# A change to a kernel

A Trainium2 kernel in raw Bass. Each change is traced through the code before it is run; then its result is given, and at the end why.

## The inputs

From the reference program:

~~~python
kernel_name = 'mk_metaformer_d2_conv_nhwc256_r4_8f92ba'
~~~

The reference program's inputs, by name, type and shape:

~~~text
x: float32 [4, 16, 16, 64]
L0_conv_Wq: float32 [64, 64]
L0_conv_Wk: float32 [64, 64]
L0_conv_Wv: float32 [64, 64]
L0_conv_w_lr: float32 [64]
L0_conv_w_forget: float32 [64]
L0_conv_w_eta: float32 [64]
L0_conv_w1_0: float32 [64, 128]
L0_conv_w2_0: float32 [128, 64]
L0_conv_w1_1: float32 [64, 128]
L0_conv_w2_1: float32 [128, 64]
L0_ffn_Wr: float32 [64, 8]
L0_ffn_br: float32 [8]
L0_ffn_ln_g: float32 [8, 64]
L0_ffn_ln_b: float32 [8, 64]
L0_ffn_W1: float32 [8, 64, 256]
L0_ffn_b1: float32 [8, 256]
L0_ffn_W2: float32 [8, 256, 64]
L0_ffn_b2: float32 [8, 64]
L1_conv_w1: float32 [1, 1, 64, 16]
L1_conv_b1: float32 [1, 1, 1, 16]
L1_conv_w2: float32 [3, 3, 64, 16]
L1_conv_b2: float32 [1, 1, 1, 16]
L1_conv_w3: float32 [1, 1, 64, 1]
L1_conv_b3: float32 [1, 1, 1, 1]
L1_ffn_U_i: float32 [64, 64]
L1_ffn_V_i: float32 [64, 64]
L1_ffn_b_i: float32 [64]
L1_ffn_U_f: float32 [64, 64]
L1_ffn_V_f: float32 [64, 64]
L1_ffn_b_f: float32 [64]
L1_ffn_U_c: float32 [64, 64]
L1_ffn_V_c: float32 [64, 64]
L1_ffn_b_c: float32 [64]
L1_ffn_U_o: float32 [64, 64]
L1_ffn_V_o: float32 [64, 64]
L1_ffn_b_o: float32 [64]
~~~

## The kernel

This version passes the check below. Parts that the changes do not touch are left out, as marked.

~~~python
from contextlib import ExitStack
import concourse.bass as bass
from concourse import mybir
import numpy as np
F32 = mybir.dt.float32
ALU = mybir.AluOpType
ACT = mybir.ActivationFunctionType
AX = mybir.AxisListType.X
B, T, C, D = 4, 16, 16, 64
DE = 128
NTOK = B * T * C
NT = NTOK // 128
E, H, HC = 8, 256, 2
W = 16
S = W * W
PADW = W + 2
KAPPA = 0.044715
RT2PI = float(np.sqrt(2.0 / np.pi))
LSTM_UN = 32
FILL, FILL_N = 4, 512
AFTER = (10, 10, 10, 4, 0)
BUSY = (12, 1, 2, 1, 2, 2, 6, 2, 3, 1, 0, 0)
MEM_UN = 4
TP = T + MEM_UN
def wide(ap, n):
    return bass.AP(ap.tensor, ap.offset, [*ap.ap, [0, n]])
def mid(ap, n):
    return bass.AP(ap.tensor, ap.offset, [ap.ap[0], [0, n], *ap.ap[1:]])
def build(nc, i_, out):
    with ExitStack() as ctx:
        def sb(name, shape):
            return ctx.enter_context(nc.sbuf_tensor(name, shape, F32))
        names = {}
        def sem(name):
            if name not in names:
                names[name] = ctx.enter_context(nc.semaphore(name))
            return names[name]
        bk = ctx.enter_context(nc.psum_tensor("bk", [128, 8, 512], F32))
        ident = sb("ident", [128, 128])
        wqkv = sb("wqkv", [128, 3 * D])
        wgate = sb("wgate", [128, 3])
# ... lines 42 to 48 left out
        w1 = sb("w1", [D + 1, E, H])
        w1g = sb("w1g", [128, E, H])
        w2 = sb("w2", [128, E, HC, D])
        b2 = sb("b2", [E, D])
        c1p = sb("c1p", [D + 1, 4, D + 1])
        c1last = sb("c1last", [D + 1, D + 1])
# ... lines 55 to 61 left out
        xs = sb("xs", [128, NT, D])
# ... lines 63 to 79 left out
        KK = sb("KK", [128, NT, 2 * D])
        QV = sb("QV", [128, NT, 2 * D])
# ... lines 82 to 89 left out
        def part(base, n, k):
            return mem[:, base:base + n * k].rearrange("p (n k) -> p n k", n=n)
        WB = B * 2 * DE
        P = part(0, B, 2 * DE)
        M = part(WB, B, 2 * DE)
        Me = part(2 * WB, B, 2 * DE)
        Pf = part(3 * WB, B, 2 * DE)
        Q = part(4 * WB, B, 2 * DE)
# ... lines 98 to 118 left out
        FW = sb("FW", [128, 2 * DE])
        g0F = KK[:, :, :].rearrange("p n c -> p (n c)")
        g1F = QV[:, :, :].rearrange("p n c -> p (n c)")
        h1F = qksq[:, :, :].rearrange("p n c -> p (n c)")
        XT = KK
        x2A = sb("x2A", [128, NTOK])
        t1T = sb("t1T", [128, NTOK])
        L = sb("L", [128, NT, E])
        L2 = sb("L2", [128, NT, E])
        eq = sb("eq", [128, NT, E])
        cum = sb("cum", [128, NT, E])
        pick1 = sb("pick1", [128, NT, E])
        pick2 = sb("pick2", [128, NT, E])
        m1 = sb("m1", [128, NT])
        m2 = sb("m2", [128, NT])
        md = sb("md", [128, NT])
        p1 = sb("p1", [128, NT])
        p2 = sb("p2", [128, NT])
        W8 = sb("W8", [128, NT, E])
        W8T = sb("W8T", [E, NTOK])
        hT = sb("hT", [128, E, HC, NTOK // 2])
        yw = [sb(f"yw{n}", [128, E, D]) for n in range(2)]
        ysum = sb("ysum", [128, NT, D])
        c1a = sb("c1a", [D + 1, D + 1])
        c1b = sb("c1b", [D + 1, D + 1])
        xcT = x2A[0:D + 1]
        img = [sb(f"img{n}", [128, PADW, PADW]) for n in range(2)]
        zim = [sb(f"zim{n}", [128, PADW, PADW]) for n in range(2)]
        rz = [sb(f"rz{n}", [128, S]) for n in range(2)]
        sc0 = sb("sc0", [128, NT, D + 1])
        b3n = sb("b3n", [128, 1])
        A3 = part(3 * WB - NT * D, NT, D)
        scanned = part(3 * WB, NT, D + 1)
        prod = part(4 * WB, NT, D + 1)
        t3T = part(0, S + 2 * LSTM_UN, B)[0:D + 1]
        hring = sb("hring", [D + 1, LSTM_UN, B])
        hist = part((S + 2 * LSTM_UN) * B, S + LSTM_UN, B)[0:D]
        lvh = sb("lvh", [D + 1, 3, D])
        gp = sb("gp", [D, B, 3])
        og = sb("og", [D, B])
        cs = [sb(f"cs{n}", [D, B, 3]) for n in range(2)]
        warm = sb("warm", [1, 2])
        idle = ctx.enter_context(nc.sbuf_tensor("idle", [128, 128 + FILL_N], mybir.dt.bfloat16))
        def inner(t):
            return t[:, 1:1 + W, 1:1 + W]
        block = ctx.enter_context(nc.Block())
        @block.sync
        def _(sp):
            sp.dma_start(xs[:, :, :], i_["x"]).then_inc(sem("ld_x"), 16)
            for dst, key, s in ((ident[:, :], "ident", "ld_id"), (wqkv[:, :], "wqkv", "ld_a"), (wgate[:, :], "wgate", "ld_a"),
                                (gaff[:, :], "gaff", "ld_g"), (gsel[:, :, :], "gsel", "ld_g"), (memw[:, :], "memw", "ld_m"),
                                (lng[:, :], "lng", "ld_w1"), (lnb[:, :], "lnb", "ld_w1"), (w1[:, :, :], "w1", "ld_w1"),
                                (w2[:, :, :, :], "w2", "ld_w2"), (b2[:, :], "b2", "ld_w2"),
                                (wr[D:128, :], "wr", "ld_r"), (br[:, :], "br", "ld_r"), (notfirst[:, :], "notfirst", "ld_r"),
                                (c1p[:, :, :], "c1p", "ld_c1"), (c1last[:, :], "c1last", "ld_c1"),
# ... lines 174 to 177 left out
            sp.wait_ge(sem("x_done"), 1)
            sp.dma_start(out, xs[:, :, :]).then_inc(sem("stored"), 16)
            sp.wait_ge(sem("stored"), 16)
        @block.gpsimd
        def _(pool):
            nc.gpsimd.memset(idle[:, :], 0.0)
            nc.gpsimd.memset(xnT[:, :], 0.0).then_inc(sem("idle"), 1)
            for t in (*kcur, h1T, dT, dh1T):
                nc.gpsimd.memset(t[:, :, :], 0.0)
# ... lines 187 to 193 left out
            for t in (*img, *zim):
                nc.gpsimd.memset(t[:, :, :], 0.0)
            nc.gpsimd.memset(qq[:, :], 0.0)
            nc.gpsimd.memset(warm[:, :], 0.0).then_inc(sem("cleared"), 1)
            def prefetch(t, n):
                nc.gpsimd.tensor_copy(kcur[n][:, :, 0:C], kview(kk, t))
                nc.gpsimd.tensor_copy(vcur[n][:, :, :], kview(vT, t))
                nc.gpsimd.tensor_copy(gcur[n][:, :, :], gates[:, :, :, bass.ds(t, 1)].rearrange("p g b o -> p g (b o)"))
                nc.gpsimd.tensor_copy(lrcur[n][:, :], lrtok[:, bass.ds(t, 1)]).then_inc(sem("pre"), 1)
            def kview(tile, t, lo=0):
                return tile[lo:128, :, bass.ds(t * C, C)]
            pool.wait_ge(sem("cleared"), 1)
            pool.wait_ge(sem("gates"), 5)
            pool.wait_ge(sem("kkT_a"), 2)
            pool.wait_ge(sem("kkT_v"), 2)
            prefetch(0, 0)
            with nc.gpsimd.Fori(0, T, MEM_UN) as i:
                for u in range(MEM_UN):
                    t = i + u
                    n = u % 2
                    pool.wait_ge(sem("pre"), t + 1)
                    pool.wait_ge(sem("m_new"), t + 1)
                    nc.gpsimd.tensor_tensor(Me[:, :, :], M[:, :, :], wide(gcur[n][:, 0, :], 2 * DE), ALU.mult)
                    nc.gpsimd.tensor_tensor(Pf[:, :, :], P[:, :, :], wide(gcur[n][:, 1, :], 2 * DE),
                                            ALU.mult).then_inc(sem("decayed"), 1)
                    pool.wait_ge(sem("decayed"), t + 1)
                    nc.gpsimd.tensor_tensor(Q[:, :, :], Pf[:, :, :], Me[:, :, :], ALU.add).then_inc(sem("Q"), 1)
                    prefetch(t + 1, 1 - n)
            pool.wait_ge(sem("pre"), T + 1)
            nc.gpsimd.memset(h1F[0:D, :], 0.0).then_inc(sem("h1F_zeros"), 1)
            nc.gpsimd.memset(w1g[:, :, :], 0.0)
            nc.gpsimd.memset(x2A[:, :], 0.0).then_inc(sem("zeros"), 1)
            pool.wait_ge(sem("zeros"), 1)
            pool.wait_ge(sem("ld_w1"), 48)
            nc.gpsimd.tensor_tensor(w1g[0:D, :, :], w1[0:D, :, :], wide(lng[:, :], H), ALU.mult).then_inc(sem("w1g"), 1)
            HU = LSTM_UN // 2
            nc.gpsimd.memset(hring[:, :, :], 0.0).then_inc(sem("h_saved"), HU + 1)
            with nc.gpsimd.Fori(0, S, LSTM_UN) as i:
                for u in (0, HU):
                    pool.wait_ge(sem("h_new"), i + (u + HU + 1))
                    nc.gpsimd.tensor_copy(hist[:, bass.ds(i + u, HU), :], hring[0:D, u:u + HU, :]).then_inc(sem("h_saved"), HU)
        @block.tensor
        def _(pe):
            up = ident[64:128, 64:128]
            def busy(count, bank):
                for _ in range(count):
                    nc.tensor.matmul(bk[:, bank, 0:512], idle[:, 0:128], idle[:, 128:128 + 512], start=True, stop=True)
            def keep_busy(place, bank):
                for _ in range(BUSY[place]):
                    nc.tensor.matmul(bk[:, bank, 0:256], idle[:, 0:128], idle[:, 128:128 + 256], start=True, stop=True)
            pe.wait_ge(sem("idle"), 1)
            busy(AFTER[2], 7)
            pe.wait_ge(sem("ld_id"), 16)
            pe.wait_ge(sem("ln"), 1)
            for n in range(NT):
                ins = nc.tensor.transpose(bk[0:D, n // 4, (n % 4) * 128:(n % 4 + 1) * 128], xn[:, n, :], ident[:, :])
                if n % 4 == 3:
                    ins.then_inc(sem("xnT_ps"), 1)
# ... lines 252 to 261 left out
            busy(AFTER[3], 0)
            pe.wait_ge(sem("KK"), 1)
            for n in range(NT):
                ins = nc.tensor.transpose(bk[:, n // 4, (n % 4) * 128:(n % 4 + 1) * 128], KK[:, n, :], ident[:, :])
            ins.then_inc(sem("kkT_ps"), 1)
            pe.wait_ge(sem("QV"), 2)
            for n in range(NT):
                ins = nc.tensor.transpose(bk[:, 4 + n // 4, (n % 4) * 128:(n % 4 + 1) * 128], QV[:, n, :], ident[:, :])
# ... lines 270 to 277 left out
            with nc.tensor.Fori(0, T, MEM_UN) as i:
                for u in range(MEM_UN):
# ... lines 280 to 289 left out
                    nc.tensor.transpose(bk[:, 2, 448:448 + D], kc[0:D, :, :].rearrange("p b c -> p (b c)"),
                                        ident[0:D, 0:D]).then_inc(sem("ktok_ps"), 1)
                    keep_busy(1, 0)
                    pe.wait_ge(sem("g0tok"), t1)
                    nc.tensor.transpose(bk[:, 0, 0:128], g0tok[:, :], ident[:, :]).then_inc(sem("g0T_ps"), 1)
                    for b in range(B):
                        ins = nc.tensor.transpose(bk[:, 3, 256 + b * D:256 + (b + 1) * D], P[D:128, b, 0:DE], up)
# ... lines 297 to 319 left out
                    pe.wait_ge(sem("g1tok"), t1)
                    nc.tensor.transpose(bk[:, 1, 128:256], g1tok[:, :], ident[:, :]).then_inc(sem("g1T_ps"), 1)
                    for b in range(B):
                        ins = nc.tensor.transpose(bk[0:D, 6, b * DE:(b + 1) * DE], P[:, b, DE:DE + D], ident[:, :])
# ... lines 324 to 344 left out
                    def grad21(b):
                        r = slice(32 * b, 32 * b + C)
                        nc.tensor.matmul(bk[:, 4 + b, 192:256], g1tok[r, :], dtok[r, :], start=True, stop=True)
                    grad21(0)
                    pe.wait_ge(sem("da1tok"), t1)
                    nc.tensor.transpose(bk[:, 1, 256:384], da1tok[:, :], ident[:, :]).then_inc(sem("da1T_ps"), 1)
                    grad21(1)
                    grad21(2)
# ... lines 353 to 396 left out
            for n in range(NT):
                if n % 4 == 0:
                    pe.wait_ge(sem("f_g1"), n // 4 + 1)
                nc.tensor.matmul(bk[:, n // 4, (n % 4) * D:(n % 4 + 1) * D], g1F[:, n * 128:(n + 1) * 128], FW[:, DE + D:2 * DE],
                                 start=True, stop=False)
                ins = nc.tensor.matmul(bk[:, n // 4, (n % 4) * D:(n % 4 + 1) * D], h1F[:, n * 128:(n + 1) * 128], ident[:, 64:128],
                                       start=False, stop=True)
                if n % 4 == 3:
                    ins.then_inc(sem("f_y"), 1)
            pe.wait_ge(sem("ld_c1"), 32)
            nc.tensor.matmul(bk[0:D + 1, 2, 0:D + 1], c1p[:, 2, :], c1last[:, :], start=True, stop=True).then_inc(sem("c1_ps"), 1)
# ... lines 408 to 413 left out
            nc.tensor.matmul(bk[0:D + 1, 3, 0:D + 1], c1p[:, 1, :], c1a[:, :], start=True, stop=True).then_inc(sem("c1_ps"), 1)
            pe.wait_ge(sem("c1"), 2)
            nc.tensor.matmul(bk[0:D + 1, 2, 0:D + 1], c1p[:, 0, :], c1b[:, :], start=True, stop=True).then_inc(sem("c1_ps"), 1)
            pe.wait_ge(sem("c1"), 3)
            busy(AFTER[1], 7)
            pe.wait_ge(sem("XT"), 1)
            for n in range(NT):
                ins = nc.tensor.transpose(bk[:, 2 + n // 4, (n % 4) * 128:(n % 4 + 1) * 128], XT[:, n, :], ident[:, :])
                if n % 4 == 3:
                    ins.then_inc(sem("XT_ps"), 1)
            pe.wait_ge(sem("ld_r"), 48)
            pe.wait_ge(sem("t1T"), 2)
            for n in range(NT):
                ins = nc.tensor.matmul(bk[:, 0, n * E:(n + 1) * E], t1T[64:128, n * 128:(n + 1) * 128], wr[64:128, :],
                                       start=True, stop=True)
            ins.then_inc(sem("logit_ps"), 1)
            pe.wait_ge(sem("x2A"), 3)
            pe.wait_ge(sem("ld_w2"), 32)
            def up_proj(hf):
                for e in range(E):
                    for c in range(HC):
                        k = hf * E * HC + e * HC + c
                        if k >= 4:
                            pe.wait_ge(sem("hT"), k - 3)
                        nc.tensor.matmul(bk[:, 4 + k % 4, :], w1g[:, e, c * 128:(c + 1) * 128],
                                         x2A[:, hf * 512:(hf + 1) * 512], start=True, stop=True).then_inc(sem("hid_ps"), 1)
            def down_proj(hf):
                pe.wait_ge(sem("hT"), (hf + 1) * E * HC)
                for j in range(4):
                    n = hf * 4 + j
                    if n >= 2:
                        pe.wait_ge(sem("yw"), n - 1)
                    for e in range(E):
                        for c in range(HC):
                            ins = nc.tensor.matmul(bk[:, 2 + n % 2, e * D:(e + 1) * D], hT[:, e, c, j * 128:(j + 1) * 128],
                                                   w2[:, e, c, :], start=(c == 0), stop=(c == HC - 1))
                    ins.then_inc(sem("y_ps"), 1)
            up_proj(0)
            pe.wait_ge(sem("W8"), 1)
            for n in range(NT):
                ins = nc.tensor.transpose(bk[0:E, n // 4, (n % 4) * 128:(n % 4 + 1) * 128], W8[:, n, :], ident[:, :])
            ins.then_inc(sem("W8T_ps"), 1)
            down_proj(0)
            up_proj(1)
            pe.wait_ge(sem("W8T"), 2)
            for n in range(NT):
                ins = nc.tensor.matmul(bk[:, 0, n * D:(n + 1) * D], W8T[:, n * 128:(n + 1) * 128], b2[:, :],
                                       start=True, stop=True)
            ins.then_inc(sem("yb_ps"), 1)
            down_proj(1)
            pe.wait_ge(sem("ln"), 2)
            for n in range(NT):
                ins = nc.tensor.transpose(bk[0:D, 4 + n // 4, (n % 4) * 128:(n % 4 + 1) * 128], xn[:, n, :], ident[:, :])
                if n % 4 == 3:
                    ins.then_inc(sem("xcT_ps"), 1)
            pe.wait_ge(sem("xcT"), 2)
            for g in range(2):
                for q in range(B):
                    ins = nc.tensor.matmul(bk[32 * q:32 * q + 32, 2 + g, 0:S], c1a[:, 32 * g:32 * g + 32],
                                           xcT[:, q * S:(q + 1) * S], start=True, stop=True)
                ins.then_inc(sem("c1out"), 1)
            def taps(bank, kind, src, first, last):
                for k in range(9):
                    ins = nc.tensor.matmul(bk[:, bank, 0:S], cw[:, kind, k, :], src[:, k // 3:k // 3 + W, k % 3:k % 3 + W],
                                           start=(first and k == 0), stop=(last and k == 8), skip_group_check=True)
                return ins
            pe.wait_ge(sem("ld_cw"), 16)
            pe.wait_ge(sem("img"), 2)
            taps(0, 0, img[0], True, False)
            taps(0, 1, img[1], False, True).then_inc(sem("z_ps"), 1)
            taps(1, 3, img[1], True, False)
            pe.wait_ge(sem("z"), 1)
            taps(0, 2, zim[0], False, True).then_inc(sem("z_ps"), 1)
            pe.wait_ge(sem("z"), 2)
            taps(1, 4, zim[0], False, True).then_inc(sem("z_ps"), 1)
            pe.wait_ge(sem("z"), 3)
            taps(1, 5, zim[1], False, True).then_inc(sem("z_ps"), 1)
            for g in range(2):
                pe.wait_ge(sem("rz"), g + 1)
                for c in range(2):
                    ins = nc.tensor.transpose(bk[:, 2 + g, c * 128:(c + 1) * 128], rz[g][:, c * 128:(c + 1) * 128], ident[:, :])
                ins.then_inc(sem("A3_ps"), 1)
            pe.wait_ge(sem("ln"), 3)
# ... lines 497 to 502 left out
            HU = LSTM_UN // 2
            def inputs_part(par, t):
                for g in range(3):
                    nc.tensor.matmul(bk[0:D, 3 * par + g, 0:HU * B], lu[:, g, :], t3T[:, bass.ds(t, HU), :] if not isinstance(t, int)
                                     else t3T[:, t:t + HU, :], start=True, stop=False, skip_group_check=True)
            inputs_part(0, 0)
            pe.wait_ge(sem("h_saved"), HU + 1)
            with nc.tensor.Fori(0, S, LSTM_UN) as i:
                for u in range(LSTM_UN):
# ... lines 512 to 514 left out
                    for g in range(3):
                        nc.tensor.matmul(bk[0:D, 3 * (u // HU) + g, (u % HU) * B:(u % HU + 1) * B], lvh[:, g, :],
                                         hring[:, (u - 1) % LSTM_UN, :], start=False, stop=True,
                                         skip_group_check=True).then_inc(sem(f"gate{g}_ps"), 1)
                    if u == 1:
                        inputs_part(1, i + HU)
# ... lines 521 to 528 left out
        def _(act):
            def table(f):
                nc.scalar.activation(warm[:, 0:1], warm[:, 1:2], f)
            def root(n):
                act.wait_ge(sem("var"), n)
                nc.scalar.activation(sd[:, :], rs[:, :], ACT.Sqrt).then_inc(sem("std"), 1)
# ... lines 535 to 537 left out
            for n in range(2):
                act.wait_ge(sem("xnT_ps"), n + 1)
                nc.scalar.copy(xnT[0:D, n * 512:(n + 1) * 512], bk[0:D, n, :]).then_inc(sem("xnT"), 1)
            act.wait_ge(sem("qkv_ps"), 4)
            qkv = bk[:, 4:8, 0:384].rearrange("p k (n c) -> p k n c", n=2)
            nc.scalar.activation(qksq[:, :, :].rearrange("p (k n) c -> p k n c", n=2), qkv[:, :, :, 0:2 * D],
                                 ACT.Square).then_inc(sem("qksq"), 1)
            nc.scalar.copy(QV[:, :, D:2 * D].rearrange("p (k n) c -> p k n c", n=2), qkv[:, :, :, 2 * D:3 * D]).then_inc(sem("QV"), 1)
            act.wait_ge(sem("qk_sq"), 1)
            nc.scalar.activation(qkr[:, :, :], qkv2[:, :, :], ACT.Sqrt).then_inc(sem("qk_n"), 1)
# ... lines 548 to 551 left out
            act.wait_ge(sem("kkT_ps"), 1)
            nc.scalar.copy(kk[:, 0:2, 0:S], bk[:, 0, :].rearrange("p (b s) -> p b s", b=2)).then_inc(sem("kkT_a"), 1)
            act.wait_ge(sem("qvT_ps"), 1)
            nc.scalar.copy(vT[:, 0:2, 0:S], bk[:, 4, :].rearrange("p (b s) -> p b s", b=2)).then_inc(sem("kkT_a"), 1)
            nc.scalar.copy(qq[0:D, 0:512], bk[0:D, 4, :]).then_inc(sem("qq"), 1)
            def tokens(t):
                return t.rearrange("p (b c) -> p b c", b=B)[:, :, 0:C]
            with nc.scalar.Fori(0, T, MEM_UN) as i:
                for u in range(MEM_UN):
# ... lines 561 to 567 left out
                    act.wait_ge(sem("g0T_ps"), t1)
                    nc.scalar.copy(g0T[:, :, :], tokens(bk[:, 0, 0:128])).then_inc(sem("g0T"), 1)
                    act.wait_ge(sem("w11T_ps"), t1)
                    nc.scalar.copy(w11T[:, :, :].rearrange("p b e -> p (b e)"), bk[:, 3, 256:512]).then_inc(sem("w11T"), 1)
                    act.wait_ge(sem("a0u"), t1)
                    nc.scalar.activation(a0t[:, :], a0u[:, :], ACT.Tanh, scale=RT2PI * KAPPA).then_inc(sem("a0t"), 1)
# ... lines 574 to 580 left out
                    act.wait_ge(sem("g1T_ps"), t1)
                    nc.scalar.copy(g1T[:, :, :], tokens(bk[:, 1, 128:256])).then_inc(sem("g1T"), 1)
                    act.wait_ge(sem("h1tok_ps"), t1)
                    nc.scalar.activation(h1tok[:, :], bk[:, 0, 128:128 + D], ACT.Copy, scale=lr).then_inc(sem("h1tok"), 1)
# ... lines 585 to 592 left out
                    act.wait_ge(sem("da1T_ps"), t1)
                    nc.scalar.copy(da1T[:, :, :], tokens(bk[:, 1, 256:384])).then_inc(sem("da1T"), 1)
                    act.wait_ge(sem("dh1tok_ps"), t1)
                    nc.scalar.activation(dh1tok[:, :], bk[:, 0, 256:256 + D], ACT.Copy, scale=lr).then_inc(sem("dh1tok"), 1)
# ... lines 597 to 599 left out
            for n in range(2):
                act.wait_ge(sem("f_a1"), n + 1)
                nc.scalar.activation(g1F[:, n * 512:(n + 1) * 512], bk[:, 6 + n, :], ACT.Gelu_apprx_tanh).then_inc(sem("f_g1"), 1)
            table(ACT.Sqrt)
            for k, dst in enumerate((c1a, c1b, c1a)):
                act.wait_ge(sem("c1_ps"), k + 1)
                nc.scalar.copy(dst[:, :], bk[0:D + 1, 2 + k % 2, 0:D + 1]).then_inc(sem("c1"), 1)
                if k == 0:
                    act.wait_ge(sem("w1row_ps"), 1)
                    act.wait_ge(sem("w1g"), 1)
                    nc.scalar.copy(w1g[D:D + 1, :, :].rearrange("p (k n) h -> p k (n h)", k=4), bk[64:65, 4:8, :]).then_inc(sem("w1row"), 1)
            root(2)
            root(3)
            table(ACT.Gelu)
            for n in range(2):
                act.wait_ge(sem("XT_ps"), n + 1)
                nc.scalar.copy(t1T[64:128, n * 512:(n + 1) * 512], bk[64:128, 2 + n, :]).then_inc(sem("t1T"), 1)
                nc.scalar.copy(x2A[0:D, n * 512:(n + 1) * 512], bk[0:D, 2 + n, :]).then_inc(sem("x2A"), 1)
            def gelus(hf):
                if hf == 1:
                    act.wait_ge(sem("y_ps"), 4)
                for k in range(hf * E * HC, (hf + 1) * E * HC):
                    e, c = k % (E * HC) // HC, k % HC
                    act.wait_ge(sem("hid_ps"), k + 1)
                    nc.scalar.activation(hT[:, e, c, :], bk[:, 4 + k % 4, :], ACT.Gelu).then_inc(sem("hT"), 1)
            act.wait_ge(sem("md"), 1)
            nc.scalar.activation(p1[:, :], md[:, :], ACT.Tanh, scale=0.5).then_inc(sem("p12"), 1)
            gelus(0)
            act.wait_ge(sem("W8T_ps"), 1)
            for n in range(2):
                nc.scalar.copy(W8T[:, n * 512:(n + 1) * 512], bk[0:E, n, :]).then_inc(sem("W8T"), 1)
            gelus(1)
            table(ACT.Sqrt)
            root(4)
            for n in range(2):
                act.wait_ge(sem("xcT_ps"), n + 1)
                nc.scalar.copy(xcT[0:D, n * 512:(n + 1) * 512], bk[0:D, 4 + n, :]).then_inc(sem("xcT"), 1)
            for g in range(2):
                act.wait_ge(sem("c1out"), g + 1)
                nc.scalar.activation(inner(img[g]), bk[:, 2 + g, 0:S].rearrange("p (y x) -> p y x", x=W), ACT.Relu).then_inc(sem("img"), 1)
            act.wait_ge(sem("ld_3"), 48)
            act.wait_ge(sem("z"), 2)
            nc.scalar.activation(rz[0][:, :], bk[:, 0, 0:S], ACT.Relu, bias=cb2[:, 0:1]).then_inc(sem("rz"), 1)
            act.wait_ge(sem("z_ps"), 4)
            nc.scalar.activation(rz[1][:, :], bk[:, 1, 0:S], ACT.Relu, bias=cb2[:, 0:1]).then_inc(sem("rz"), 1)
            root(5)
            table(ACT.Tanh)
            act.wait_ge(sem("rec_init"), 1)
            HU = LSTM_UN // 2
            with nc.scalar.Fori(0, S, LSTM_UN) as i:
                for u in range(LSTM_UN):
                    t1 = i + (u + 1)
                    cols = slice((u % HU) * B, (u % HU + 1) * B)
                    bank = 3 * (u // HU)
                    act.wait_ge(sem("gate0_ps"), t1)
                    nc.scalar.activation(gp[:, :, 0:2], wide(bk[0:D, bank, cols], 2), ACT.Tanh)
                    act.wait_ge(sem("gate1_ps"), t1)
                    nc.scalar.activation(bk[0:D, 6, 1:3 * B:3], bk[0:D, bank + 1, cols], ACT.Tanh, scale=0.5).then_inc(sem("in_gate"), 1)
                    act.wait_ge(sem("gate2_ps"), t1)
                    nc.scalar.activation(og[:, :], bk[0:D, bank + 2, cols], ACT.Tanh, scale=0.5)
                    act.wait_ge(sem("c_new"), t1)
                    nc.scalar.activation(bk[0:D, 6, 16:16 + B], cs[u % 2][:, :, 2], ACT.Tanh, scale=0.5).then_inc(sem("tanh_c"), 1)
        @block.vector
        def _(dve):
            links, norms = [0], [0]
            def link(ins):
                links[0] += 1
                ins.then_inc(sem("dve"), 1)
                dve.wait_ge(sem("dve"), links[0])
            def newton(y, v, tmp):
                link(nc.vector.tensor_tensor(tmp, y, y, ALU.mult))
                link(nc.vector.scalar_tensor_tensor(tmp, tmp, -0.5, v, ALU.mult, ALU.mult))
                link(nc.vector.scalar_tensor_tensor(y, tmp, 1.5, y, ALU.add, ALU.mult))
            def rstd():
                norms[0] += 1
                dve.wait_ge(sem("std"), norms[0])
                link(nc.vector.reciprocal(sd[:, :], sd[:, :]))
                newton(sd[:, :], rs[:, :], nt[:, 0:NT])
            def norm(src, dst, eps, signal):
                for n in range(NT):
                    ins = nc.vector.bn_stats(bst[:, n, :], src[:, n, :])
                link(ins)
                for n in range(NT):
                    ins = nc.vector.bn_aggr(mv[:, n, :], bst[:, n, :])
                link(ins)
                nc.vector.tensor_scalar(rs[:, :], mv[:, :, 1], eps, None, ALU.add).then_inc(sem("var"), 1)
                nc.vector.tensor_tensor(xc[:, :, :], src, wide(mv[:, :, 0], D), ALU.subtract)
                rstd()
                ins = nc.vector.tensor_tensor(dst, xc[:, :, :], wide(sd[:, :], D), ALU.mult)
                if signal:
                    ins.then_inc(sem(signal), 1)
                return ins
            dve.wait_ge(sem("ld_x"), 16)
            norm(xs[:, :, :], xn[:, :, :], 1e-6, "ln")
            dve.wait_ge(sem("ld_m"), 16)
            nc.vector.tensor_copy(P[:, :, :], mid(memw[:, :], B)).then_inc(sem("p1_new"), 1)
            dve.wait_ge(sem("qksq"), 1)
            link(nc.vector.tensor_reduce(qkr[:, :, :], qksq[:, :, :].rearrange("p n (a c) -> p n a c", a=2), AX, ALU.add))
# ... lines 698 to 702 left out
            def unit(dst, a):
                return nc.vector.tensor_tensor(dst.rearrange("p (k n) c -> p k n c", n=2), qkv[:, :, :, a * D:(a + 1) * D],
                                               wide(qkr[:, :, a].rearrange("p (k n) -> p k n", n=2), D), ALU.mult)
            unit(KK[:, :, 0:D], 1)
            unit(KK[:, :, D:2 * D], 1).then_inc(sem("KK"), 1)
            unit(QV[:, :, 0:D], 0).then_inc(sem("QV"), 1)
            dve.wait_ge(sem("ld_g"), 32)
            dve.wait_ge(sem("gS"), 2)
# ... lines 711 to 729 left out
            with nc.vector.Fori(0, T, MEM_UN) as i:
                for u in range(MEM_UN):
# ... lines 732 to 739 left out
                    dve.wait_ge(sem("h1T"), t1)
                    nc.vector.tensor_tensor(hv[64:128, :, :], h1T[64:128, :, 0:C], vc[64:128, :, :], ALU.subtract).then_inc(sem("hv"), 1)
                    dve.wait_ge(sem("a0tq"), t1)
                    nc.vector.scalar_tensor_tensor(a0y[:, :], a0s[:, :], -1.0, a0y[:, :], ALU.add, ALU.mult).then_inc(sem("a0z"), 1)
# ... lines 744 to 770 left out
            dve.wait_ge(sem("zeros"), 1)
            nc.vector.memset(x2A[D:D + 1, :], 1.0).then_inc(sem("x2A"), 1)
            dve.wait_ge(sem("m_new"), T + 1)
            link(nc.vector.tensor_tensor(FW2[:, :, :], P[:, 0:2, :], P[:, 2:4, :], ALU.add))
# ... lines 775 to 782 left out
            for n in range(2):
                dve.wait_ge(sem("f_y"), n + 1)
                ins = nc.vector.tensor_tensor(xs[:, 4 * n:4 * n + 4, :], xs[:, 4 * n:4 * n + 4, :],
                                              bk[:, n, 0:4 * D].rearrange("p (n d) -> p n d", n=4), ALU.add)
                link(ins)
            link(norm(xs[:, :, :], XT[:, :, D:2 * D], 1e-5, None))
            link(nc.vector.tensor_tensor(st[:, :], sd[:, :], sd[:, :], ALU.mult))
            link(nc.vector.tensor_tensor(rs[:, :], mv[:, :, 1], st[:, :], ALU.mult))
            nc.vector.tensor_scalar(rs[:, :], rs[:, :], 1e-5, None, ALU.add).then_inc(sem("var"), 1)
            rstd()
            nc.vector.tensor_tensor(XT[:, :, 0:D], XT[:, :, D:2 * D], wide(sd[:, :], D), ALU.mult).then_inc(sem("XT"), 1)
            dve.wait_ge(sem("logit_ps"), 1)
            link(nc.vector.tensor_tensor(L[:, :, :], bk[:, 0, 0:NT * E].rearrange("p (n e) -> p n e", n=NT), mid(br[:, :], NT), ALU.add))
            def first_max(src, m, pick):
                link(nc.vector.tensor_reduce(m[:, :], src[:, :, :], AX, ALU.max))
                link(nc.vector.tensor_tensor(eq[:, :, :], src[:, :, :], wide(m[:, :], E), ALU.is_equal))
                flat = "p n e -> p (n e)"
                link(nc.vector.tensor_tensor_scan(cum[:, :, :].rearrange(flat), notfirst[:, :], eq[:, :, :].rearrange(flat),
                                                  0.0, ALU.mult, ALU.add))
                link(nc.vector.scalar_tensor_tensor(pick[:, :, :], cum[:, :, :], 1.0, eq[:, :, :], ALU.is_equal, ALU.mult))
            first_max(L, m1, pick1)
            link(nc.vector.scalar_tensor_tensor(L2[:, :, :], pick1[:, :, :], -3.0e38, L[:, :, :], ALU.mult, ALU.add))
            first_max(L2, m2, pick2)
            nc.vector.tensor_tensor(md[:, :], m1[:, :], m2[:, :], ALU.subtract).then_inc(sem("md"), 1)
            dve.wait_ge(sem("p12"), 1)
            nc.vector.tensor_scalar(p2[:, :], p1[:, :], -0.5, 0.5, ALU.mult, ALU.add)
            link(nc.vector.tensor_scalar(p1[:, :], p1[:, :], 0.5, 0.5, ALU.mult, ALU.add))
            link(nc.vector.tensor_tensor(pick1[:, :, :], pick1[:, :, :], wide(p1[:, :], E), ALU.mult))
            link(nc.vector.tensor_tensor(pick2[:, :, :], pick2[:, :, :], wide(p2[:, :], E), ALU.mult))
            nc.vector.tensor_tensor(W8[:, :, :], pick1[:, :, :], pick2[:, :, :], ALU.add).then_inc(sem("W8"), 1)
            def combine(hf):
                for j in range(4):
                    n = hf * 4 + j
                    if n == NT - 1:
                        dve.wait_ge(sem("ysum"), n)
                        nc.vector.tensor_tensor(xs[:, 0:n, :], xs[:, 0:n, :], ysum[:, 0:n, :], ALU.add)
                    dve.wait_ge(sem("y_ps"), n + 1)
                    nc.vector.tensor_tensor(yw[n % 2][:, :, :], bk[:, 2 + n % 2, :].rearrange("p (e d) -> p e d", e=E),
                                            wide(W8[:, n, :], D), ALU.mult).then_inc(sem("yw"), 1)
                    dve.wait_ge(sem("yw"), n + 1)
                    nc.vector.tensor_reduce(ysum[:, n, :], yw[n % 2][:, :, :].rearrange("p e d -> p d e"), AX, ALU.add).then_inc(sem("ysum"), 1)
            nc.vector.memset(t3T[D:D + 1, :, :], 1.0).then_inc(sem("t3T"), 1)
            dve.wait_ge(sem("ld_l"), 32)
            nc.vector.memset(lvh[D:D + 1, :, :], 0.0)
            nc.vector.tensor_scalar(lvh[0:D, :, :], lv[:, :, :], 0.5, None, ALU.mult)
            dve.wait_ge(sem("ld_3"), 48)
            nc.vector.tensor_scalar(b3n[:, :], b3[:, :], -1.0, None, ALU.mult)
            dve.wait_ge(sem("W8"), 1)
            combine(0)
            dve.wait_ge(sem("yb_ps"), 1)
            link(nc.vector.tensor_tensor(xs[:, :, :], xs[:, :, :], bk[:, 0, :].rearrange("p (n d) -> p n d", n=NT), ALU.add))
            combine(1)
            dve.wait_ge(sem("ysum"), NT)
            link(nc.vector.tensor_tensor(xs[:, NT - 1, :], xs[:, NT - 1, :], ysum[:, NT - 1, :], ALU.add))
            norm(xs[:, :, :], xn[:, :, :], 1e-6, "ln")
            dve.wait_ge(sem("ln"), 2)
            nc.vector.tensor_tensor(xs[:, :, :], xs[:, :, :], xn[:, :, :], ALU.add)
            for k, (need, bank) in enumerate(((1, 0), (2, 0), (3, 1))):
                dve.wait_ge(sem("z_ps"), need)
                nc.vector.tensor_scalar(inner(zim[bank]), bk[:, bank, 0:S].rearrange("p (y x) -> p y x", x=W), cb2[:, 0:1], None,
                                        ALU.add).then_inc(sem("z"), 1)
            for g in range(2):
                dve.wait_ge(sem("A3_ps"), g + 1)
                for c in range(2):
                    ins = nc.vector.tensor_copy(A3[:, c::2, 32 * g:32 * g + 32],
                                                bk[:, 2 + g, c * 128:(c + 1) * 128].rearrange("p (q o) -> p q o", q=B))
                link(ins)
            link(nc.vector.tensor_tensor(prod[:, :, 1:D + 1], A3[:, :, :], mid(w3[:, :], NT), ALU.mult))
            link(nc.vector.tensor_reduce(st[:, :], prod[:, :, 1:D + 1], AX, ALU.add))
            link(nc.vector.tensor_scalar(prod[:, :, 0:1], wide(st[:, :], 1), -1.0, b3n[:, 0:1], ALU.mult, ALU.add))
            link(nc.vector.tensor_tensor_scan(scanned[:, :, :].rearrange("p n d -> p (n d)"), sc0[:, :, :].rearrange("p n d -> p (n d)"),
                                              prod[:, :, :].rearrange("p n d -> p (n d)"), 0.0, ALU.mult, ALU.subtract))
            link(nc.vector.tensor_tensor(xs[:, :, :], xs[:, :, :], scanned[:, :, 0:D], ALU.add))
            norm(xs[:, :, :], xn[:, :, :], 1e-5, "ln")
            for n in range(2):
                dve.wait_ge(sem("t3T_ps"), n + 1)
# ... lines 859 to 866 left out
            HU = LSTM_UN // 2
# ... lines 868 to 886 left out
def layouts(a):
# ... lines 888 to 916 left out
    w2 = np.asarray(a["L1_conv_w2"]).reshape(9, D, 16).transpose(1, 0, 2)
# ... lines 918 to 931 left out
    o["cb2"] = np.tile(np.asarray(a["L1_conv_b2"]).reshape(16), 8)[:, None]
# ... lines 933 to 937 left out
def kernel(**inputs):
# ... lines 939 to 942 left out
    for name, v in layouts(inputs).items():
        arrays[f"in_{name}"] = v
        aps[name] = nc.dram_tensor(f"in_{name}", v.shape, mybir.dt.from_np(v.dtype), kind="ExternalInput").ap()
    out = nc.dram_tensor("out", (128, NT, D), F32, kind="ExternalOutput").ap()
# ... lines 947 to 951 left out
~~~

## The check

Each version is built for the chip and then run in the instruction-level simulator with its race detector on. The run must end, and the outputs must be finite and agree with the reference within bounds. A version can fail by a data race, a semaphore race, a deadlock, NaN or inf, wrong values, a read of memory that it has not written, or a refusal by the build. The simulator fills memory that was never written with NaN and refuses most reads of bytes that still belong to an earlier tile. The race detector takes semaphore waits and drains, with what follows from them, as order. Queue order serves between TensorE's matmuls and transposes, except in the row-tile case below; on another engine it does not order a compute instruction's write after an earlier compute instruction's read, whatever the distance. It also counts as data races, when nothing orders them, two engines on one PSUM bank and 32-partition quadrant, reads included; two matmuls from different row tiles of one tiling mode into one bank and quadrant; and two Pool instructions in which different Q7 cores both read or both write the same 16 partitions, the cores being counted from each operand's start partition. A wait on an engine's compute instruction covers its earlier compute instructions. Most reads of SBUF or PSUM bytes last written under another tensor's name are refused, padding included.

## Change 1, to the kernel above

~~~diff
--- before.py
+++ after.py
@@ -18,8 +18,8 @@
 RT2PI = float(np.sqrt(2.0 / np.pi))
 LSTM_UN = 32
 FILL, FILL_N = 4, 512
-AFTER = (10, 10, 10, 4, 0)
-BUSY = (12, 1, 2, 1, 2, 2, 6, 2, 3, 1, 0, 0)
+AFTER = (10, 14, 10, 4, 0)
+BUSY = (12, 1, 4, 1, 2, 2, 7, 2, 3, 1, 1, 0)
 MEM_UN = 4
 TP = T + MEM_UN
 def wide(ap, n):
@@ -137,8 +137,13 @@
         W8 = sb("W8", [128, NT, E])
         W8T = sb("W8T", [E, NTOK])
         hT = sb("hT", [128, E, HC, NTOK // 2])
-        yw = [sb(f"yw{n}", [128, E, D]) for n in range(2)]
-        ysum = sb("ysum", [128, NT, D])
+        yT = [sb(f"yT{n}", [128, NTOK // 2]) for n in range(2)]
+        fold = sb("fold", [128, D])
+        pick3 = sb("pick3", [128, E])
+        halves = QV[:, :, :].rearrange("p n c -> p (n c)")
+        W3 = halves[:, 0:NTOK // 2].bitcast(mybir.dt.bfloat16)
+        sel = halves[:, NTOK // 2:NTOK].bitcast(mybir.dt.bfloat16)
+        rest = KK[:, :, :].rearrange("p n c -> p (n c)")
         c1a = sb("c1a", [D + 1, D + 1])
         c1b = sb("c1b", [D + 1, D + 1])
         xcT = x2A[0:D + 1]
@@ -226,6 +231,9 @@
             pool.wait_ge(sem("zeros"), 1)
             pool.wait_ge(sem("ld_w1"), 48)
             nc.gpsimd.tensor_tensor(w1g[0:D, :, :], w1[0:D, :, :], wide(lng[:, :], H), ALU.mult).then_inc(sem("w1g"), 1)
+            pool.wait_ge(sem("f_y"), 2)
+            pool.wait_ge(sem("w1g"), 1)
+            nc.gpsimd.memset(W3, 0.0).then_inc(sem("zeros3"), 1)
             HU = LSTM_UN // 2
             nc.gpsimd.memset(hring[:, :, :], 0.0).then_inc(sem("h_saved"), HU + 1)
             with nc.gpsimd.Fori(0, S, LSTM_UN) as i:
@@ -429,38 +437,55 @@
             ins.then_inc(sem("logit_ps"), 1)
             pe.wait_ge(sem("x2A"), 3)
             pe.wait_ge(sem("ld_w2"), 32)
-            def up_proj(hf):
-                for e in range(E):
-                    for c in range(HC):
-                        k = hf * E * HC + e * HC + c
-                        if k >= 4:
-                            pe.wait_ge(sem("hT"), k - 3)
-                        nc.tensor.matmul(bk[:, 4 + k % 4, :], w1g[:, e, c * 128:(c + 1) * 128],
-                                         x2A[:, hf * 512:(hf + 1) * 512], start=True, stop=True).then_inc(sem("hid_ps"), 1)
-            def down_proj(hf):
-                pe.wait_ge(sem("hT"), (hf + 1) * E * HC)
+            def up_proj(g):
+                for c in range(HC):
+                    k = g * HC + c
+                    if k >= 4:
+                        pe.wait_ge(sem("hT"), k - 3)
+                    nc.tensor.matmul(bk[:, 4 + k % 4, :], w1g[:, g % E, c * 128:(c + 1) * 128],
+                                     x2A[:, g // E * 512:(g // E + 1) * 512], start=True, stop=True).then_inc(sem("hid_ps"), 1)
+            def spread(g):
+                if g >= 2:
+                    pe.wait_ge(sem("hw"), g - 1)
+                nc.tensor.matmul(bk[:, g % 2, :], sel[:, g % E * 128:(g % E + 1) * 128], W3[:, g // E * 512:(g // E + 1) * 512],
+                                 start=True, stop=True).then_inc(sem("spread"), 1)
+            def down_proj(g):
+                hf, e = g // E, g % E
+                if e == 0:
+                    nc.tensor.matmul(bk[0:D, 2 + hf, :], b2[:, :], W8T[:, hf * 512:(hf + 1) * 512], start=True, stop=False,
+                                     skip_group_check=True)
+                pe.wait_ge(sem("hw"), g + 1)
+                for c in range(HC):
+                    ins = nc.tensor.matmul(bk[c * D:(c + 1) * D, 2 + hf, :], w2[:, e, c, :], hT[:, e, c, :],
+                                           start=(e == 0 and c == 1), stop=(e == E - 1), skip_group_check=True)
+                ins.then_inc(sem("down"), 1)
+            def back(hf):
+                pe.wait_ge(sem("yT"), hf + 1)
                 for j in range(4):
-                    n = hf * 4 + j
-                    if n >= 2:
-                        pe.wait_ge(sem("yw"), n - 1)
-                    for e in range(E):
-                        for c in range(HC):
-                            ins = nc.tensor.matmul(bk[:, 2 + n % 2, e * D:(e + 1) * D], hT[:, e, c, j * 128:(j + 1) * 128],
-                                                   w2[:, e, c, :], start=(c == 0), stop=(c == HC - 1))
-                    ins.then_inc(sem("y_ps"), 1)
-            up_proj(0)
+                    ins = nc.tensor.matmul(bk[:, 2 + hf, j * D:(j + 1) * D], yT[hf][:, j * 128:(j + 1) * 128], fold[:, :],
+                                           start=True, stop=True)
+                ins.then_inc(sem("back"), 1)
+            for g in range(3):
+                up_proj(g)
             pe.wait_ge(sem("W8"), 1)
             for n in range(NT):
                 ins = nc.tensor.transpose(bk[0:E, n // 4, (n % 4) * 128:(n % 4 + 1) * 128], W8[:, n, :], ident[:, :])
             ins.then_inc(sem("W8T_ps"), 1)
-            down_proj(0)
-            up_proj(1)
+            for g in range(3, 5):
+                up_proj(g)
+            pe.wait_ge(sem("sel"), 1)
+            pe.wait_ge(sem("W3"), 2)
             pe.wait_ge(sem("W8T"), 2)
-            for n in range(NT):
-                ins = nc.tensor.matmul(bk[:, 0, n * D:(n + 1) * D], W8T[:, n * 128:(n + 1) * 128], b2[:, :],
-                                       start=True, stop=True)
-            ins.then_inc(sem("yb_ps"), 1)
-            down_proj(1)
+            for g in range(2 * E):
+                spread(g)
+                if g + 5 < 2 * E:
+                    up_proj(g + 5)
+                if g >= 1:
+                    down_proj(g - 1)
+                if g == E + 2:
+                    back(0)
+            down_proj(2 * E - 1)
+            back(1)
             pe.wait_ge(sem("ln"), 2)
             for n in range(NT):
                 ins = nc.tensor.transpose(bk[0:D, 4 + n // 4, (n % 4) * 128:(n % 4 + 1) * 128], xn[:, n, :], ident[:, :])
@@ -615,20 +640,25 @@
                 act.wait_ge(sem("XT_ps"), n + 1)
                 nc.scalar.copy(t1T[64:128, n * 512:(n + 1) * 512], bk[64:128, 2 + n, :]).then_inc(sem("t1T"), 1)
                 nc.scalar.copy(x2A[0:D, n * 512:(n + 1) * 512], bk[0:D, 2 + n, :]).then_inc(sem("x2A"), 1)
-            def gelus(hf):
-                if hf == 1:
-                    act.wait_ge(sem("y_ps"), 4)
-                for k in range(hf * E * HC, (hf + 1) * E * HC):
-                    e, c = k % (E * HC) // HC, k % HC
-                    act.wait_ge(sem("hid_ps"), k + 1)
-                    nc.scalar.activation(hT[:, e, c, :], bk[:, 4 + k % 4, :], ACT.Gelu).then_inc(sem("hT"), 1)
+            def gelus(g):
+                if g >= E:
+                    act.wait_ge(sem("down"), g - E + 1)
+                for c in range(HC):
+                    act.wait_ge(sem("hid_ps"), g * HC + c + 1)
+                    nc.scalar.activation(hT[:, g % E, c, :], bk[:, 4 + (g * HC + c) % 4, :], ACT.Gelu).then_inc(sem("hT"), 1)
             act.wait_ge(sem("md"), 1)
             nc.scalar.activation(p1[:, :], md[:, :], ACT.Tanh, scale=0.5).then_inc(sem("p12"), 1)
-            gelus(0)
+            for g in range(3):
+                gelus(g)
             act.wait_ge(sem("W8T_ps"), 1)
+            act.wait_ge(sem("W3"), 2)
             for n in range(2):
                 nc.scalar.copy(W8T[:, n * 512:(n + 1) * 512], bk[0:E, n, :]).then_inc(sem("W8T"), 1)
-            gelus(1)
+            for g in range(3, 2 * E):
+                gelus(g)
+                if g == E + 1:
+                    act.wait_ge(sem("down"), E)
+                    nc.scalar.copy(yT[0][:, :], bk[:, 2, :]).then_inc(sem("yT"), 1)
             table(ACT.Sqrt)
             root(4)
             for n in range(2):
@@ -810,30 +840,38 @@
             link(nc.vector.tensor_tensor(pick1[:, :, :], pick1[:, :, :], wide(p1[:, :], E), ALU.mult))
             link(nc.vector.tensor_tensor(pick2[:, :, :], pick2[:, :, :], wide(p2[:, :], E), ALU.mult))
             nc.vector.tensor_tensor(W8[:, :, :], pick1[:, :, :], pick2[:, :, :], ALU.add).then_inc(sem("W8"), 1)
-            def combine(hf):
-                for j in range(4):
-                    n = hf * 4 + j
-                    if n == NT - 1:
-                        dve.wait_ge(sem("ysum"), n)
-                        nc.vector.tensor_tensor(xs[:, 0:n, :], xs[:, 0:n, :], ysum[:, 0:n, :], ALU.add)
-                    dve.wait_ge(sem("y_ps"), n + 1)
-                    nc.vector.tensor_tensor(yw[n % 2][:, :, :], bk[:, 2 + n % 2, :].rearrange("p (e d) -> p e d", e=E),
-                                            wide(W8[:, n, :], D), ALU.mult).then_inc(sem("yw"), 1)
-                    dve.wait_ge(sem("yw"), n + 1)
-                    nc.vector.tensor_reduce(ysum[:, n, :], yw[n % 2][:, :, :].rearrange("p e d -> p d e"), AX, ALU.add).then_inc(sem("ysum"), 1)
+            nc.vector.tensor_tensor(fold[:, :], ident[:, 0:D], ident[:, D:2 * D], ALU.add)
+            link(nc.vector.tensor_tensor(pick3[:, :], ident[:, 0:E], ident[:, 32:32 + E], ALU.add))
+            link(nc.vector.tensor_tensor(pick3[:, :], pick3[:, :], ident[:, 64:64 + E], ALU.add))
+            nc.vector.tensor_copy(sel.rearrange("p (e m) -> p e m", e=E), wide(pick3[:, :], 128)).then_inc(sem("sel"), 1)
             nc.vector.memset(t3T[D:D + 1, :, :], 1.0).then_inc(sem("t3T"), 1)
             dve.wait_ge(sem("ld_l"), 32)
             nc.vector.memset(lvh[D:D + 1, :, :], 0.0)
             nc.vector.tensor_scalar(lvh[0:D, :, :], lv[:, :, :], 0.5, None, ALU.mult)
             dve.wait_ge(sem("ld_3"), 48)
             nc.vector.tensor_scalar(b3n[:, :], b3[:, :], -1.0, None, ALU.mult)
-            dve.wait_ge(sem("W8"), 1)
-            combine(0)
-            dve.wait_ge(sem("yb_ps"), 1)
-            link(nc.vector.tensor_tensor(xs[:, :, :], xs[:, :, :], bk[:, 0, :].rearrange("p (n d) -> p n d", n=NT), ALU.add))
-            combine(1)
-            dve.wait_ge(sem("ysum"), NT)
-            link(nc.vector.tensor_tensor(xs[:, NT - 1, :], xs[:, NT - 1, :], ysum[:, NT - 1, :], ALU.add))
+            dve.wait_ge(sem("zeros3"), 1)
+            dve.wait_ge(sem("W8T_ps"), 1)
+            for n in range(2):
+                cols = slice(n * 512, (n + 1) * 512)
+                link(nc.vector.tensor_copy(W3[0:E, cols], bk[0:E, n, :]))
+                link(nc.vector.tensor_tensor(rest[32:32 + E, cols], bk[0:E, n, :], W3[0:E, cols], ALU.subtract))
+                link(nc.vector.tensor_copy(W3[32:32 + E, cols], rest[32:32 + E, cols]))
+                nc.vector.tensor_tensor(W3[64:64 + E, cols], rest[32:32 + E, cols], W3[32:32 + E, cols],
+                                        ALU.subtract).then_inc(sem("W3"), 1)
+            def add_back(hf):
+                dve.wait_ge(sem("back"), hf + 1)
+                link(nc.vector.tensor_tensor(xs[:, 4 * hf:4 * hf + 4, :], xs[:, 4 * hf:4 * hf + 4, :],
+                                             bk[:, 2 + hf, 0:4 * D].rearrange("p (n d) -> p n d", n=4), ALU.add))
+            for g in range(2 * E):
+                dve.wait_ge(sem("hT"), (g + 1) * HC)
+                dve.wait_ge(sem("spread"), g + 1)
+                nc.vector.tensor_tensor(hT[:, g % E, :, :], hT[:, g % E, :, :], mid(bk[:, g % 2, :], HC), ALU.mult).then_inc(sem("hw"), 1)
+                if g == E + 3:
+                    add_back(0)
+            dve.wait_ge(sem("down"), 2 * E)
+            nc.vector.tensor_copy(yT[1][:, :], bk[:, 3, :]).then_inc(sem("yT"), 1)
+            add_back(1)
             norm(xs[:, :, :], xn[:, :, :], 1e-6, "ln")
             dve.wait_ge(sem("ln"), 2)
             nc.vector.tensor_tensor(xs[:, :, :], xs[:, :, :], xn[:, :, :], ALU.add)
~~~

### Trace

1. The diff, hunk by hunk.
 - `AFTER[1]` goes from 10 to 14, `BUSY[2]` 2 to 4, `BUSY[6]` 6 to 7, `BUSY[10]` 0 to 1: filler matmul counts.
 - `yw` and `ysum` go; `yT` (two [128,512]), `fold`, `pick3` come; `W3` and `sel` are bf16 views of `QV`, `rest` an fp32 view of `KK`.
 - Pool: memset of `W3` after `f_y` ≥ 2, incrementing `zeros3`.
 - PE: `up_proj(g)`, `spread(g)`, `down_proj(g)`, `back(hf)`; banks 4–7, 0–1, 2–3, 2–3; semaphores `hid_ps`, `spread`, `down`, `back`.
 - ACT: `gelus(g)` per group; `W8T` copies now after `W3` ≥ 2; copy to `yT[0]` inside the gelu loop.
 - DVE: builds `fold`, `pick3`, `sel`, `W3`; scales `hT` in place (`hw`); copies `yT[1]`; `add_back`.

2. Filler counts. `busy(AFTER[1], 7)` writes bank 7 just after `pe.wait_ge(sem("c1"), 3)`, with start and stop set. More matmuls of the same kind on the same queue add no new operand or bank. The places `BUSY[6]` and `BUSY[10]` are used in left-out lines; nothing printed shows what they meet.

3. Views. 512 fp32 columns of `QV` give 1024 bf16 columns, so `W3` is [128,1024] and `sel` is [128, 8·128]. Both matmul operands of `spread` are bf16 and the output is fp32, 512 columns, one bank. The names of the bytes remain `QV` and `KK`. Who still reads `QV` as `g1F`? The `f_y` matmuls do; Pool waits `f_y` ≥ 2 and DVE waited on it earlier in its own stream. Who still reads `KK` as `XT`? The PE transposes do, before the logit matmuls; DVE waits `logit_ps` first. These close.

4. Contents of `W3`. Pool zeroes all 128 rows; DVE waits `zeros3` and then writes rows 0–7, 32–39 and 64–71. `sel` has ones at exactly those rows, through `pick3`. Each of the DVE steps that feeds another is under `link`. The subtract takes one PSUM input and one SBUF input; the later one takes two SBUF inputs, both starting at partition 32. The three bf16 pieces restore W8 closely. ACT's read of banks 0 and 1 waits `W3` ≥ 2, so it does not meet DVE's reads there. `spread(0)` waits `W8T` ≥ 2, `W3` ≥ 2 and `sel`, so it does not meet either.

5. Banks 2–3. `b2` starts bank 2+hf on partitions 0–63; c=1 at e=0 starts on partitions 64–127. Does the second start clear the bits of the first? The Trainium skill's PSUM page limits the clearing to the bank in the quadrants written, so quadrants 2–3 are cleared and 0–1 kept. c=0 then adds to the bias. This closes.

6. Spread banks. `spread(g)` rewrites bank g%2 after `hw` ≥ g−1, which counts the DVE read of group g−2. DVE's multiply g waits `hT` ≥ 2(g+1) and `spread` ≥ g+1. `gelus(g)` for g ≥ 8 waits `down` ≥ g−7, so the readers of `hT[:, g-8]` have finished. No race shows.

7. Can the PE, ACT and DVE counts all be met? Start-up: `up_proj(0)` to `up_proj(2)` use k = 0..5; k=4 and 5 wait `hT` ≥ 1 and 2, from `gelus(0)`. ACT runs gelus 0–2. `up_proj(3)` has k = 6, 7 and needs `hT` 3 and 4; `up_proj(4)` has k = 8, 9 and needs 5 and 6. ACT has 6 after `gelus(2)`. The W8T steps then complete, with PE's transposes issued before `up_proj(3)`. No cycle here.

8. Main PE loop, first trips. Trip g issues `spread(g)`, then `up_proj(g + 5)` while g+5 < 16, then `down_proj(g - 1)`. `up_proj(g+5)` has k = 2g+10 and 2g+11 and waits `hT` ≥ 2g+7 and 2g+8, so it needs `gelus(g+3)`.
 - g=0: needs `hT` 7, 8, from `gelus(3)`, which has `hid_ps` from `up_proj(3)`. Met.
 - g=1: needs 9, 10, from `gelus(4)`. Met; `down_proj(0)` then waits `hw` ≥ 1, met.
 - g=5: needs 17, 18, from `gelus(8)`, which waits `down` ≥ 1; `down_proj(0)` was in trip 1. Met.
 - g=6: needs 19, 20, from `gelus(9)`, which waits `down` ≥ 2; `down_proj(1)` was in trip 2. Met. Trip 6 ends with `down_proj(5)`, so `down` reaches 6.

9. Where does ACT stand now? After `gelus(9)`, E+1 = 9, so it runs `act.wait_ge(sem("down"), E)`, that is `down` ≥ 8, ahead of `gelus(10)`. `hT` stands at 2·10 = 20, and the only increments of `hT` are in `gelus`.

10. Trip g=7 on PE. `spread(7)` waits `hw` ≥ 6: group 5 was scaled by DVE, met. `up_proj(12)` follows: k = 24, `pe.wait_ge(sem("hT"), 21)`. Value 21 comes from `gelus(10)` with c=0. That is behind ACT's wait for `down` ≥ 8.

11. Could `down` reach 8 without this trip passing? `down_proj(6)` is in trip 7 after `up_proj(12)`, and `down_proj(7)` is in trip 8. Both follow the blocked wait in PE's own stream; `down` can only be 6. Could another printed line increment `down`? `ins.then_inc(sem("down"), 1)` in `down_proj` is the only one. DVE cannot help: it stops after group 7 for lack of `spread` 9. PE waits on ACT, ACT waits on PE.

12. Does timing matter? No: the cycle depends on program order alone, PE at `hT` ≥ 21 with `hT` at 20, ACT at `down` ≥ 8 with `down` at 6. In this part both streams are unrolled Python with no branch.

13. Remaining places. `back(0)` at g=10, the `yT[1]` copy at `down` ≥ 16 and `add_back(1)` come after the stall and are never reached. `yT` is incremented by ACT, then by DVE after `down` ≥ 16, which follows `back(0)` in PE's stream, so its order would be sound. Left-out lines (several in each engine block) are not needed for the cycle.

14. Weighing. Steps 2–8 show no race, unwritten read or illegal operand ahead of the stall. The cycle of steps 9–11 is certain on every schedule. The forecast is that PE and ACT wait on each other for ever in trip 7 of the expert loop.

Verdict before the run: it deadlocks (chance of passing: 3 in 100).

### Result

The version deadlocked.

~~~text
DeadlockException: Deadlock detected!
simulate(): machine quiescent with 42 timeline(s) still parked — deadlock:
  core 0 I-1007: parked on SemWait { wait: SyncWait { sync_type: semaphore, id: 194, ant_name: Some("hT"), wait_mode: sem_ge_imm, wait_value: Some(21), wait_reg: None }, receive_overhead_ns: 29 }
  core 0 I-1785: parked on SemWait { wait: SyncWait { sync_type: semaphore, id: 202, ant_name: Some("down"), wait_mode: sem_ge_imm, wait_value: Some(8), wait_reg: None }, receive_overhead_ns: 8 }
  core 0 I-2539: parked on SemWait { wait: SyncWait { sync_type: semaphore, id: 200, ant_name: Some("spread"), wait_mode: sem_ge_imm, wait_value: Some(9), wait_reg: None }, receive_overhead_ns: 7 }
[cut]
~~~

## Trying a fix

Steps 9 to 11 found this: PE is parked at `hT` 21, ACT at `down` 8, DVE at `spread` 9. `down_proj(7)` follows `up_proj(13)`, which needs `hT` 24, so ACT's copy must follow `gelus(11)`, at `E + 3`. That keeps it ahead of `back(0)`.

~~~diff
--- before.py
+++ after.py
@@ -657,5 +657,5 @@
             for g in range(3, 2 * E):
                 gelus(g)
-                if g == E + 1:
+                if g == E + 3:
                     act.wait_ge(sem("down"), E)
                     nc.scalar.copy(yT[0][:, :], bk[:, 2, :]).then_inc(sem("yT"), 1)
~~~

With `hT` at 24, PE can pass `up_proj(13)` and `down_proj(7)` can bring `down` to 8. The copy then releases `back(0)` in trip 10, and DVE's `add_back(0)` follows group 11. `gelus(11)` itself needs only `down` 4. Bank 2 is idle during the copy, since group 8 uses bank 3. The remaining risk is a fault hidden behind the stall, or one from the fillers in left-out lines. Chance of passing: 88 in 100.

The patched version passed the check.

The run confirms that the stall is gone and that no second fault in the check lay behind it; the patched version was not run on a chip. The patch cures the fault and keeps the whole change; the copy to `yT[0]` merely follows two more gelu groups. By the printed waits `E + 4` or `E + 5` would serve too, since `back(0)` comes after `up_proj(15)`, which needs nothing beyond `gelus(13)`.

## Why change 1 failed

The deciding rule comes from the code: each stream issues its waits in program order, so a wait is met only if the increments it counts do not stand behind something it holds back. Before the change, `down_proj(0)` stood ahead of `up_proj(1)` on the tensor engine, so the scalar engine's wait on `y_ps` between the halves needed no later gelu. A chip would hang too; the Trainium skill's hang page names an unsatisfiable set of semaphore waits as a cause.

The trace in hindsight. The forecast was right, and steps 9 to 11 decided it, the vector engine's place included. Step 2 left the fillers at `BUSY[6]` and `BUSY[10]` open because their lines are left out; the patched version keeps both values and passes, which settles that doubt for the check. The same pass bears out, for the check, the views, spread banks and bias accumulation of steps 3 to 6. The trace named no second fault, and none showed.

To carry over. When a software pipeline runs one engine several groups ahead and a drain is placed inside another engine's loop, tabulate for that point the count it waits for and the count the first engine needs to get there. Here the drain on `down` ≥ 8 had to follow `gelus(11)`, because `up_proj(13)` precedes `down_proj(7)`.
